# Two low-rank expert layers with top-two token routing and a residual

A Trainium2 kernel in raw Bass, and a series of changes to it. Each change is traced through the code, then its result is given.

The kernel sends 1024 tokens of width 512, as eight tiles of 128, through two layers of low-rank experts and writes the result. The tensor engine transposes weights and tokens into six PSUM banks in the order given by `FILLS`. For each name in `SPLITS` the scalar engine stores a high part and counts `hi_ready`; the vector engine subtracts that part to get the low part and counts `lo_ready`, both in the order of `SPLITS`. `split_matmul` builds a product from three matmuls over high and low parts, while the vector engine computes the top-two gates as interleaved generators and the scalar engine supplies the exponentials. Semaphores such as `filled`, `emptied`, `H_ready`, `qp_ready` and `bp_ready` order the reuse of every bank and buffer across the engines.

## The inputs

The reference program's inputs, by name, type and shape:

~~~text
x: float32 [32, 32, 512]
itok_B_3_7: int32 [32]
itok_B_0_7: int32 [32]
L0_cond_A: float32 [8, 512, 16]
L0_cond_B: float32 [8, 16, 512]
L0_ffn_W_base: float32 [512, 512]
L0_ffn_b_base: float32 [512]
L0_ffn_W_router: float32 [8, 512]
L0_ffn_A: float32 [8, 16, 512]
L0_ffn_B: float32 [8, 512, 16]
L1_cond_W: float32 [512, 512]
L1_cond_Wr: float32 [8, 512]
L1_cond_A: float32 [8, 16, 512]
L1_cond_B: float32 [8, 512, 16]
L1_ffn_A: float32 [4, 16, 512]
L1_ffn_B: float32 [4, 512, 16]
L1_ffn_Wr: float32 [4, 512]
~~~

## The kernel

This version passes the check below.

~~~python
from contextlib import ExitStack
import concourse.bass as bass
from concourse import mybir
P = 128
F32 = mybir.dt.float32
I32 = mybir.dt.int32
F32R = mybir.dt.float32r
BF16 = mybir.dt.bfloat16
ALU = mybir.AluOpType
ACT = mybir.ActivationFunctionType
AX_X = mybir.AxisListType.X
L0_SCALE = 32.0 / 16.0
L1_SCALE = 32.0 / 16.0
FFN_SCALE = 16.0 / 16.0 ** 0.5
LANG_BIAS = 5.0
TOP_K = 2.0
LEAST = 2.0 ** -126
def adaln_ffn_two_layers(nc, x, ids0, ids1, c0A, c0B, f0W, f0b, f0Wr, f0A, f0B, c1W, c1Wr, c1A, c1B, f1A, f1B, f1Wr, out):
    NB, S, D = x.shape
    N = NB * S
    TILES = N // P
    HALF = TILES // 2
    C = D // P
    E, R = c0B.shape[0], c0B.shape[1]
    ER = E * R
    E4 = f1A.shape[0]
    ER4 = E4 * R
    NPP = ER4 + E4
    N0 = ER + E
    NQ = ER + E + NPP
    TPB = 2
    GROUPS = [range(0, 4), range(4, 6), range(6, 8)]
    HALVES = [range(0, HALF), range(HALF, TILES)]
    assert ER == P and 2 * ER4 == P and D == 4 * P and TPB * NQ <= 512 and TILES == 8
    WARM = [8, 3, 0]
    FILLS = [["c0B", "x1", "x3", "small", "x5", "a0", "f1B", "b0", "b1", "b2", "m2"],
             ["x0", "x2", "f0A", "x4", "x7", "c1A", "a1", "m0", "m1"],
             ["fW0"], ["fW1"], ["fW2", "x6"], ["fW3", "f0B"]]
    COPIED = ["f0A", "small", "f0B", "c1A", "f1B", "b0", "b1", "b2"]
    SPLITS = ["c0B", "x0", "x1", "x2", "x3", "c0A", "fW0", "fW1", "fW2", "fW3", "H0", "M1", "x4", "x5", "x6", "x7", "f0B", "a0", "H1", "f1B", "a1", "m0",
              "m1", "m2"]
    with ExitStack() as ctx:
        def sb(name, shape, dt=F32):
            return ctx.enter_context(nc.sbuf_tensor(name, shape, dt))
        def bank(name):
            return ctx.enter_context(nc.psum_tensor(name, [P, 512], F32))
        def sem(name):
            return ctx.enter_context(nc.semaphore(name))
        def pair(name, shape):
            return sb(name + "_hi", shape, F32R), sb(name + "_lo", shape, F32R)
        x_sb = sb("x_sb", [P, TILES, D])
        c0B_sb = sb("c0B_sb", [P, D])
        c0A_sb = sb("c0A_sb", [P, E, C, R])
        f0W_sb = sb("f0W_sb", [P, C, D])
        f0A_sb = sb("f0A_sb", [P, D])
        f0Wr_sb = sb("f0Wr_sb", [E, D])
        f0b_sb = sb("f0b_sb", [C, P])
        f0B_sb = sb("f0B_sb", [P, E, C, R])
        c1W_sb = sb("c1W_sb", [P, C, D])
        c1Wr_sb = sb("c1Wr_sb", [E, D])
        c1A_sb = sb("c1A_sb", [P, D])
        c1B_sb = sb("c1B_sb", [P, E, C, R])
        pp_sb = sb("pp_sb", [NPP, D])
        f1B_sb = sb("f1B_sb", [P, E4, C, R])
        ids0_i = sb("ids0_i", [P, NB], I32)
        ids1_i = sb("ids1_i", [NB, 1], I32)
        c0A_er = sb("c0A_er", [P, C, E, R])
        f0B_er = sb("f0B_er", [P, C, E, R])
        c1B_er = sb("c1B_er", [P, C, E, R])
        f1B_er = sb("f1B_er", [P, C, E4, R])
        ident = sb("ident", [P, P])
        batch_of_token = sb("batch_of_token", [P, NB, S], BF16)
        part_i = sb("part_i", [P, 1], I32)
        part_f = sb("part_f", [P, 1])
        expert_i = sb("expert_i", [P, E], I32)
        expert_f = sb("expert_f", [P, E])
        at_least = sb("at_least", [P, E, E])
        ids0_f = sb("ids0_f", [P, NB])
        ids1_f = sb("ids1_f", [NB, 1])
        below = sb("below", [P, NB])
        mask0 = sb("mask0", [P, NB])
        lang_bias = sb("lang_bias", [P, E], BF16)
        c0BT = pair("c0BT", [P, C, ER])
        c0A_split = pair("c0A", [P, C, E, R])
        f0WT = pair("f0WT", [P, C, D])
        f0T_narrow = sb("f0T_narrow", [P, C, N0])
        M1 = pair("M1", [P, D])
        M1_narrow = sb("M1_narrow", [P, N0])
        f0BT = pair("f0BT", [P, D])
        bcol = sb("bcol", [P, C])
        ppT = sb("ppT", [P, C, NPP])
        Q = sb("Q", [P, C, NQ])
        c1BP = sb("c1BP", [P, NPP])
        f1BT_hi2 = sb("f1BT_hi2", [P, D], F32R)
        f1BT_lo = sb("f1BT_lo", [ER4, D], F32R)
        BT_full = sb("BT_full", [P, D])
        xT = sb("xT", [P, C, N])
        xTs = pair("xTs", [P, C, N])
        H_full = sb("H_full", [P, N])
        H = pair("H", [P, N])
        logits = sb("logits", [P, 2, HALF, E])
        top = sb("top", [P, 2, HALF])
        shifted = sb("shifted", [P, 2, HALF, E])
        expd = sb("expd", [P, 2, HALF, E])
        ahead = sb("ahead", [P, 2, HALF, E, E])
        before = sb("before", [P, 2, HALF, E, E], BF16)
        rank = sb("rank", [P, 2, HALF, E])
        picked = sb("picked", [P, 2, HALF, E])
        total = sb("total", [P, 2, HALF])
        inv = sb("inv", [P, 2, HALF])
        gated = sb("gated", [P, TILES, ER])
        gatedT = pair("gatedT", [P, N])
        gatedT1 = sb("gatedT1", [P, N])
        mixedT = sb("mixedT", [P, N], F32R)
        out_sb = sb("out_sb", [P, TILES, D])
        wide = [bank("w0"), bank("w1")]
        cbank = [bank(f"c{i}") for i in range(TILES // TPB)]
        tbank = [bank("t0"), bank("t1"), *cbank]
        ld = {k: sem("ld_" + k) for k in ("c0B", "x01", "x23", "xh1", "c0A", "f0W", "f0A", "small", "router", "ids",
                                          "f0B", "c1W", "c1A", "c1B", "f1B", "pp")}
        filled = [sem(f"filled{k}") for k in range(len(FILLS))]
        emptied = [sem(f"emptied{k}") for k in range(len(FILLS))]
        hi_ready = sem("hi_ready")
        lo_ready = sem("lo_ready")
        consts_made = sem("consts_made")
        repacked = sem("repacked")
        pool_step = sem("pool_step")
        setup_step = sem("setup_step")
        lang_ready = sem("lang_ready")
        h0_done = sem("h0_done")
        H_ready = sem("H_ready")
        m1_wide_done = sem("m1_wide_done")
        m1_narrow_done = sem("m1_narrow_done")
        log0_done = sem("log0_done")
        narrow_ready = sem("narrow_ready")
        qp_done = sem("qp_done")
        qp_ready = sem("qp_ready")
        bp_done = sem("bp_done")
        bp_ready = sem("bp_ready")
        xT_ready = sem("xT_ready")
        shifted_ready = sem("shifted_ready")
        exp_ready = sem("exp_ready")
        gated_ready = sem("gated_ready")
        x1T_done = sem("x1T_done")
        x1T_ready = sem("x1T_ready")
        log1_done = sem("log1_done")
        mid_done = sem("mid_done")
        y_done = sem("y_done")
        y_out = sem("y_out")
        tile6_out = sem("tile6_out")
        stored = sem("stored")
        dve_step = sem("dve_step")
        x_tok = x.rearrange("b s d -> (b s) d").rearrange("(i p) d -> p i d", p=P)
        out_tok = out.rearrange("b s d -> (b s) d").rearrange("(i p) d -> p i d", p=P)
        def er_rows(w):
            return w.rearrange("e r d -> (e r) d")
        def four_rows(w):
            return w.rearrange("e (p j) r -> p e (j r)", j=C)
        def o4(ap):
            return ap.rearrange("q (p j) -> q j p", j=C)
        def fill_bank(name):
            return next(k for k, fills in enumerate(FILLS) if name in fills)
        def fill_count(name):
            return FILLS[fill_bank(name)].index(name) + 1
        def copied_count(name):
            return sum(k in COPIED for k in FILLS[fill_bank(name)][:fill_count(name)])
        def split_count(name):
            return SPLITS.index(name) + 1
        def cols(ap, n, at=0):
            return ap[:, at:at + C * n].rearrange("p (c n) -> p c n", n=n)
        def tokens(tiles):
            return slice(tiles[0] * P, (tiles[-1] + 1) * P)
        def er(w, j):
            return w[:, j, :, :].rearrange("p e r -> p (e r)")
        def x1T_bank(h, j):
            return [cbank[2 * h], cbank[2 * h + 1], wide[0], wide[1]][j]
        def y_bank(i):
            return [*wide, *cbank[0:3], *wide, cbank[0]][i]
        WR_AT, B_AT, PP_AT = C * E, 2 * C * E, 2 * C * E + C
        block = ctx.enter_context(nc.Block())
        @block.sync
        def _(sp):
            sp.dma_start(c0B_sb[:, :], er_rows(c0B)).then_inc(ld["c0B"], 16)
            sp.dma_start(x_sb[:, 0:2, :], x_tok[:, 0:2, :]).then_inc(ld["x01"], 16)
            sp.dma_start(x_sb[:, 2:4, :], x_tok[:, 2:4, :]).then_inc(ld["x23"], 16)
            sp.dma_start(f0W_sb[:, :, :], f0W.rearrange("(k p) d -> p k d", p=P)).then_inc(ld["f0W"], 16)
            sp.dma_start(f0A_sb[:, :], er_rows(f0A)).then_inc(ld["f0A"], 16)
            sp.dma_start(c0A_sb[:, :, :, :].rearrange("p e j r -> p e (j r)"), four_rows(c0A)).then_inc(ld["c0A"], 16)
            sp.dma_start(c1Wr_sb[:, :], c1Wr).then_inc(ld["small"], 16)
            sp.dma_start(f0b_sb[:, :], f0b.rearrange("(c p) -> c p", p=P)).then_inc(ld["small"], 16)
            sp.dma_start(pp_sb[0:ER4, :], er_rows(f1A)).then_inc(ld["pp"], 16)
            sp.dma_start(pp_sb[ER4:NPP, :], f1Wr).then_inc(ld["pp"], 16)
            sp.dma_start(x_sb[:, HALF:TILES, :], x_tok[:, HALF:TILES, :]).then_inc(ld["xh1"], 16)
            sp.dma_start(f0B_sb[:, :, :, :].rearrange("p e j r -> p e (j r)"), four_rows(f0B)).then_inc(ld["f0B"], 16)
            sp.dma_start(c1A_sb[:, :], er_rows(c1A)).then_inc(ld["c1A"], 16)
            sp.dma_start(c1W_sb[:, :, :], c1W.rearrange("(p j) d -> p j d", j=C)).then_inc(ld["c1W"], 16)
            sp.dma_start(c1B_sb[:, :, :, :].rearrange("p e j r -> p e (j r)"), four_rows(c1B)).then_inc(ld["c1B"], 16)
            sp.dma_start(f1B_sb[:, :, :, :].rearrange("p e j r -> p e (j r)"), four_rows(f1B)).then_inc(ld["f1B"], 16)
            for i in range(TILES):
                if i == 6:
                    sp.wait_ge(tile6_out, 1)
                else:
                    sp.wait_ge(y_out, i + 1 if i < 6 else i)
                sp.dma_start(out_tok[:, i, :], out_sb[:, i, :]).then_inc(stored, 16)
            sp.wait_ge(stored, 16 * TILES)
        @block.gpsimd
        def _(pool):
            nc.gpsimd.memset(ident[:, :], 0.0).then_inc(pool_step, 1)
            pool.wait_ge(pool_step, 1)
            nc.gpsimd.affine_select(out=ident[:, :], in_=ident[:, :], compare_op=ALU.not_equal, fill=1.0, base=0,
                                    pattern=[[-1, P]], channel_multiplier=1).then_inc(consts_made, 1)
            nc.gpsimd.iota(part_i[:, :], pattern=[[0, 1]], base=0, channel_multiplier=1).then_inc(consts_made, 1)
            nc.gpsimd.iota(expert_i[:, :], pattern=[[1, E]], base=0, channel_multiplier=0).then_inc(consts_made, 1)
            nc.gpsimd.memset(at_least[:, :, :], 0.0).then_inc(pool_step, 1)
            pool.wait_ge(pool_step, 2)
            nc.gpsimd.affine_select(out=at_least[:, :, :], in_=at_least[:, :, :], compare_op=ALU.is_gt, fill=LEAST,
                                    base=0, pattern=[[1, E], [-1, E]], channel_multiplier=0).then_inc(consts_made, 1)
            def repack(k, src, dst):
                pool.wait_ge(ld[k], 16)
                nc.gpsimd.tensor_copy(dst[:, :, :, :], src[:, :, :, :].rearrange("p e j r -> p j e r")).then_inc(repacked, 1)
            def x_full(i):
                s = slice(i * P, (i + 1) * P)
                pool.wait_ge(lo_ready, split_count(f"x{i}"))
                nc.gpsimd.tensor_tensor(xT[:, :, s], xTs[0][:, :, s].bitcast(F32), xTs[1][:, :, s].bitcast(F32),
                                        ALU.add).then_inc(xT_ready, 1)
            repack("c0A", c0A_sb, c0A_er)
            for i in range(HALF):
                x_full(i)
            nc.gpsimd.memset(batch_of_token[:, :, :], 0.0).then_inc(pool_step, 1)
            pool.wait_ge(pool_step, 3)
            nc.gpsimd.affine_select(out=batch_of_token[:, :, :], in_=batch_of_token[:, :, :], compare_op=ALU.not_equal,
                                    fill=1.0, base=0, pattern=[[-1, NB], [0, S]],
                                    channel_multiplier=1).then_inc(consts_made, 1)
            repack("f0B", f0B_sb, f0B_er)
            repack("c1B", c1B_sb, c1B_er)
            repack("f1B", f1B_sb, f1B_er)
            for i in range(HALF, TILES):
                x_full(i)
        @block.scalar
        def _(act):
            act.dma_start(ids0_i[:, :], ids0.rearrange("(a b) -> a b", a=1).to_broadcast([P, NB])).then_inc(ld["ids"], 16)
            act.dma_start(ids1_i[:, :], ids1.rearrange("(b a) -> b a", a=1)).then_inc(ld["ids"], 16)
            act.dma_start(f0Wr_sb[:, :], f0Wr).then_inc(ld["router"], 16)
            exps_done = [0]
            def exps(e, tiles):
                slot = 0 if e == E else 1
                exps_done[0] += 1
                act.wait_ge(shifted_ready, exps_done[0])
                n = len(tiles)
                nc.scalar.activation(expd[:, slot, 0:n, 0:e], shifted[:, slot, 0:n, 0:e],
                                     ACT.Exp).then_inc(exp_ready, 1)
            def take(name):
                act.wait_ge(filled[fill_bank(name)], fill_count(name))
                return tbank[fill_bank(name)]
            def free(name, ins):
                ins.then_inc(emptied[fill_bank(name)], 1)
            def x_tile(i):
                t = take(f"x{i}")
                nc.scalar.copy(xTs[0][:, :, i * P:(i + 1) * P], cols(t, P)).then_inc(hi_ready, 1)
            def H_half(h):
                s = tokens(HALVES[h])
                act.wait_ge(H_ready, h + 1)
                nc.scalar.copy(H[0][:, s], H_full[:, s]).then_inc(hi_ready, 1)
            def gated_T(name, tiles):
                t = take(name)
                nc.scalar.copy(gatedT[0][:, tokens(tiles)], t[:, 0:len(tiles) * P]).then_inc(hi_ready, 1)
            def mixed_T(name, tiles):
                t = take(name)
                nc.scalar.copy(mixedT[0:ER4, tokens(tiles)], t[0:ER4, 0:len(tiles) * P]).then_inc(hi_ready, 1)
            def gated_T1(name, tiles):
                t = take(name)
                free(name, nc.scalar.copy(gatedT1[:, tokens(tiles)], t[:, 0:len(tiles) * P]))
            def emit(i):
                act.wait_ge(y_done, i + 1)
                nc.scalar.copy(out_sb[:, i, :], y_bank(i)[:, :]).then_inc(y_out, 1)
            t = take("c0B")
            nc.scalar.copy(c0BT[0][:, :, :], cols(t, ER)).then_inc(hi_ready, 1)
            for i in range(HALF):
                x_tile(i)
            act.wait_ge(ld["c0A"], 16)
            nc.scalar.copy(c0A_split[0][:, :, :, :], c0A_sb[:, :, :, :].rearrange("p e j r -> p j e r")).then_inc(hi_ready, 1)
            for j in range(C):
                t = take(f"fW{j}")
                nc.scalar.copy(f0WT[0][:, j, :], t[:, :]).then_inc(hi_ready, 1)
            H_half(0)
            t = take("small")
            nc.scalar.copy(f0T_narrow[:, :, ER:N0], cols(t, E))
            nc.scalar.copy(bcol[:, :], t[:, B_AT:PP_AT])
            nc.scalar.copy(ppT[:, :, :], cols(t, NPP, PP_AT))
            free("small", nc.scalar.copy(Q[:, :, ER:ER + E], cols(t, E, WR_AT)))
            act.wait_ge(m1_wide_done, 1)
            nc.scalar.copy(M1[0][:, :], wide[1][:, :]).then_inc(hi_ready, 1)
            act.wait_ge(m1_narrow_done, 1)
            nc.scalar.copy(M1_narrow[:, :], cbank[3][:, 0:N0]).then_inc(narrow_ready, 1)
            x_tile(4)
            x_tile(5)
            exps(E, HALVES[0])
            x_tile(6)
            x_tile(7)
            t = take("f0B")
            free("f0B", nc.scalar.activation(o4(BT_full[:, :]), cols(t, P), ACT.Copy, scale=L0_SCALE))
            act.wait_ge(emptied[fill_bank("f0B")], copied_count("f0B"))
            nc.scalar.copy(f0BT[0][:, :], BT_full[:, :]).then_inc(hi_ready, 1)
            act.wait_ge(qp_done, 1)
            nc.scalar.copy(Q[:, :, ER + E:NQ], cols(wide[1], NPP)).then_inc(qp_ready, 1)
            gated_T("a0", HALVES[0])
            H_half(1)
            t = take("c1A")
            free("c1A", nc.scalar.copy(Q[:, :, 0:ER], cols(t, ER)))
            act.wait_ge(lo_ready, split_count("f0B"))
            t = take("f1B")
            free("f1B", nc.scalar.activation(o4(BT_full[0:ER4, :]), cols(t[0:ER4, :], P), ACT.Copy, scale=FFN_SCALE))
            act.wait_ge(emptied[fill_bank("f1B")], copied_count("f1B"))
            nc.scalar.copy(f1BT_hi2[ER4:P, :], BT_full[0:ER4, :])
            nc.scalar.copy(f1BT_hi2[0:ER4, :], BT_full[0:ER4, :]).then_inc(hi_ready, 1)
            act.wait_ge(bp_done, 1)
            nc.scalar.activation(c1BP[:, :], wide[0][:, 0:NPP], ACT.Copy, scale=L1_SCALE).then_inc(bp_ready, 1)
            exps(E, HALVES[1])
            gated_T("a1", HALVES[1])
            exps(E, GROUPS[0])
            gated_T1("b0", GROUPS[0])
            exps(E4, GROUPS[0])
            exps(E, GROUPS[1])
            gated_T1("b1", GROUPS[1])
            exps(E, GROUPS[2])
            mixed_T("m0", GROUPS[0])
            exps(E4, GROUPS[1])
            gated_T1("b2", GROUPS[2])
            mixed_T("m1", GROUPS[1])
            exps(E4, GROUPS[2])
            for i in range(4):
                emit(i)
            mixed_T("m2", GROUPS[2])
            emit(4)
            emit(5)
            emit(7)
        @block.vector
        def _(dve):
            steps = [0]
            gates_done = [0]
            def count(ins):
                steps[0] += 1
                ins.then_inc(dve_step, 1)
                return steps[0]
            def take(name):
                dve.wait_ge(filled[fill_bank(name)], fill_count(name))
                return tbank[fill_bank(name)]
            def free(name, ins):
                ins.then_inc(emptied[fill_bank(name)], 1)
            def low(name, lo, full, hi):
                dve.wait_ge(hi_ready, split_count(name))
                return nc.vector.tensor_tensor(lo, full, hi.bitcast(F32), ALU.subtract).then_inc(lo_ready, 1)
            def low_T(name, lo, hi, n, rows=P):
                t = tbank[fill_bank(name)]
                low(name, lo, cols(t[0:rows, :], n) if len(lo.shape) == 3 else t[0:rows, 0:n], hi)
            def x_tile(i):
                s = slice(i * P, (i + 1) * P)
                low_T(f"x{i}", xTs[1][:, :, s], xTs[0][:, :, s], P)
            def H_half(h):
                s = tokens(HALVES[h])
                nb = NB // 2
                dve.wait_ge(h0_done, h + 1)
                m = mask0[:, h * nb:(h + 1) * nb].unsqueeze(2).to_broadcast([P, nb, S])
                nc.vector.tensor_tensor(H_full[:, s].rearrange("p (b s) -> p b s", s=S),
                                        wide[0][:, :].rearrange("p (b s) -> p b s", s=S), m, ALU.mult).then_inc(H_ready, 1)
            def H_low(h):
                s = tokens(HALVES[h])
                low(f"H{h}", H[1][:, s], H_full[:, s], H[0][:, s])
            def interleave(*jobs):
                jobs = list(jobs)
                while jobs:
                    jobs = [job for job in jobs if next(job, "over") != "over"]
            def gate(slot, tiles, e, w, log_at, h_at):
                n = len(tiles)
                lg = logits[:, slot, 0:n, 0:e]
                ah = ahead[:, slot, 0:n, 0:e, 0:e]
                bf = before[:, slot, 0:n, 0:e, 0:e]
                sh = shifted[:, slot, 0:n, 0:e]
                ex = expd[:, slot, 0:n, 0:e]
                pk = picked[:, slot, 0:n, 0:e]
                tot = total[:, slot, 0:n]
                banks = [(k, cbank[tiles[k] // TPB][:, 0:TPB * w].rearrange("p (t n) -> p t n", n=w))
                         for k in range(0, n, TPB)]
                for k, b in banks:
                    at = count(nc.vector.tensor_copy(lg[:, k:k + TPB, :], b[:, :, log_at:log_at + e]))
                yield
                dve.wait_ge(dve_step, at)
                topped = count(nc.vector.tensor_reduce(top[:, slot, 0:n], lg, axis=AX_X, op=ALU.max))
                at = count(nc.vector.tensor_tensor(ah, lg.unsqueeze(2).to_broadcast([P, n, e, e]),
                                                   lg.unsqueeze(3).to_broadcast([P, n, e, e]), ALU.subtract))
                dve.wait_ge(dve_step, topped)
                nc.vector.tensor_tensor(sh, lg, top[:, slot, 0:n].unsqueeze(2).to_broadcast([P, n, e]),
                                        ALU.subtract).then_inc(shifted_ready, 1)
                yield
                dve.wait_ge(dve_step, at)
                at = count(nc.vector.tensor_tensor(bf, ah, at_least[:, 0:e, 0:e].unsqueeze(1).to_broadcast([P, n, e, e]),
                                                   ALU.is_ge))
                yield
                dve.wait_ge(dve_step, at)
                at = count(nc.vector.tensor_reduce(rank[:, slot, 0:n, 0:e], bf, axis=AX_X, op=ALU.add))
                yield
                gates_done[0] += 1
                dve.wait_ge(exp_ready, gates_done[0])
                dve.wait_ge(dve_step, at)
                at = count(nc.vector.scalar_tensor_tensor(out=pk, in0=rank[:, slot, 0:n, 0:e], scalar=TOP_K, in1=ex,
                                                          op0=ALU.is_lt, op1=ALU.mult))
                yield
                dve.wait_ge(dve_step, at)
                at = count(nc.vector.reduce_sum(tot, pk, axis=AX_X))
                yield
                dve.wait_ge(dve_step, at)
                at = count(nc.vector.reciprocal(inv[:, slot, 0:n], tot))
                yield
                dve.wait_ge(dve_step, at)
                for k in range(n):
                    b = banks[k // TPB][1]
                    last = nc.vector.scalar_tensor_tensor(
                        out=gated[:, tiles[k], 0:e * R].rearrange("p (e r) -> p e r", r=R),
                        in0=pk[:, k, :].unsqueeze(2).to_broadcast([P, e, R]), scalar=inv[:, slot, k:k + 1],
                        in1=b[:, k % TPB, h_at:h_at + e * R].rearrange("p (e r) -> p e r", r=R),
                        op0=ALU.mult, op1=ALU.mult)
                last.then_inc(gated_ready, 1)
            def x1T_half(h):
                s = tokens(HALVES[h])
                dve.wait_ge(xT_ready, HALF * (h + 1))
                for j in range(C):
                    dve.wait_ge(x1T_done, h * C + j + 1)
                    nc.vector.scalar_tensor_tensor(out=xT[:, j, s], in0=x1T_bank(h, j)[:, :], scalar=bcol[:, j:j + 1],
                                                   in1=xT[:, j, s], op0=ALU.add, op1=ALU.add).then_inc(x1T_ready, 1)
                    yield
            def gated_low(name, tiles):
                s = tokens(tiles)
                low_T(name, gatedT[1][:, s], gatedT[0][:, s], len(tiles) * P)
            def mixed_low(name, tiles):
                s = tokens(tiles)
                low_T(name, mixedT[ER4:P, s], mixedT[0:ER4, s], len(tiles) * P, ER4)
            def gate0(h):
                dve.wait_ge(log0_done, h + 1)
                yield from gate(0, HALVES[h], E, N0, ER, 0)
            def gate1(g):
                dve.wait_ge(log1_done, g + 1)
                yield from gate(0, GROUPS[g], E, NQ, ER, 0)
            def gate2(g):
                dve.wait_ge(mid_done, g + 1)
                yield from gate(1, GROUPS[g], E4, NQ, ER + E + ER4, ER + E)
            nc.vector.memset(lang_bias[:, :], 0.0).then_inc(setup_step, 1)
            dve.wait_ge(consts_made, 3)
            nc.vector.tensor_copy(part_f[:, :], part_i[:, :]).then_inc(setup_step, 1)
            nc.vector.tensor_copy(expert_f[:, :], expert_i[:, :]).then_inc(setup_step, 1)
            low_T("c0B", c0BT[1][:, :, :], c0BT[0][:, :, :], ER)
            for i in range(HALF):
                x_tile(i)
            dve.wait_ge(ld["ids"], 32)
            nc.vector.tensor_copy(ids0_f[:, :], ids0_i[:, :]).then_inc(setup_step, 1)
            nc.vector.tensor_copy(ids1_f[:, :], ids1_i[:, :]).then_inc(setup_step, 1)
            dve.wait_ge(setup_step, 5)
            nc.vector.tensor_scalar(mask0[:, :], ids0_f[:, :], -float(R), part_f[:, 0:1], ALU.mult,
                                    ALU.add).then_inc(setup_step, 1)
            nc.vector.tensor_scalar(lang_bias[0:NB, :], expert_f[0:NB, :], ids1_f[:, 0:1], LANG_BIAS, ALU.is_equal,
                                    ALU.mult).then_inc(lang_ready, 1)
            dve.wait_ge(setup_step, 6)
            nc.vector.tensor_single_scalar(below[:, :], mask0[:, :], float(R) - 0.5, op=ALU.is_lt).then_inc(setup_step, 1)
            dve.wait_ge(setup_step, 7)
            nc.vector.scalar_tensor_tensor(out=mask0[:, :], in0=mask0[:, :], scalar=-0.5, in1=below[:, :], op0=ALU.is_gt,
                                           op1=ALU.mult).then_inc(setup_step, 1)
            dve.wait_ge(setup_step, 8)
            low("c0A", c0A_split[1][:, :, :, :], c0A_sb[:, :, :, :].rearrange("p e j r -> p j e r"), c0A_split[0][:, :, :, :])
            H_half(0)
            for j in range(C):
                low_T(f"fW{j}", f0WT[1][:, j, :], f0WT[0][:, j, :], D)
            H_low(0)
            t = take("f0A")
            free("f0A", nc.vector.tensor_copy(f0T_narrow[:, :, 0:ER], cols(t, ER)))
            low("M1", M1[1][:, :], wide[1][:, :], M1[0][:, :])
            x_tile(4)
            x_tile(5)
            dve.wait_ge(consts_made, 4)
            interleave(gate0(0))
            x_tile(6)
            x_tile(7)
            low("f0B", f0BT[1][:, :], BT_full[:, :], f0BT[0][:, :])
            gated_low("a0", HALVES[0])
            H_half(1)
            H_low(1)
            low("f1B", f1BT_lo[:, :], BT_full[0:ER4, :], f1BT_hi2[0:ER4, :])
            interleave(x1T_half(0), gate0(1))
            gated_low("a1", HALVES[1])
            interleave(gate1(0))
            interleave(x1T_half(1))
            interleave(gate2(0))
            interleave(gate1(1))
            second = gate1(2)
            for _ in range(3):
                next(second)
            interleave(second, gate2(1))
            mixed_low("m0", GROUPS[0])
            interleave(gate2(2))
            mixed_low("m1", GROUPS[1])
            mixed_low("m2", GROUPS[2])
            dve.wait_ge(y_done, 7)
            nc.vector.tensor_copy(out_sb[:, 6, :], y_bank(6)[:, :]).then_inc(tile6_out, 1)
        @block.tensor
        def _(pe):
            def fill(name):
                k, n = fill_bank(name), fill_count(name)
                if n > 1:
                    before = FILLS[k][n - 2]
                    if before in COPIED:
                        pe.wait_ge(emptied[k], copied_count(before))
                    else:
                        pe.wait_ge(lo_ready, split_count(before))
                return tbank[fill_bank(name)]
            def done(name, ins):
                ins.then_inc(filled[fill_bank(name)], 1)
            def transposes(dst, n, src):
                for c in range(n):
                    s = src(c)
                    k, m = s.shape
                    last = nc.tensor.transpose(dst[0:m, c * k:(c + 1) * k], s, ident[0:k, 0:k])
                return last
            def split_matmul(dst, a, b, start, stop, skip=False):
                nc.tensor.matmul(dst, a[0], b[1], start=start, stop=False, skip_group_check=skip)
                nc.tensor.matmul(dst, a[0], b[0], start=False, stop=False, skip_group_check=skip)
                return nc.tensor.matmul(dst, a[1], b[0], start=False, stop=stop, skip_group_check=skip)
            def part(p, *idx):
                return p[0][idx], p[1][idx]
            def x_tile(i):
                n = f"x{i}"
                done(n, transposes(fill(n), C, lambda c: x_sb[:, i, c * P:(c + 1) * P]))
            def h0(h, tiles):
                pe.wait_ge(lo_ready, split_count(f"x{tiles[-1]}"))
                at = (tiles[0] - HALVES[h][0]) * P
                for c in range(C):
                    last = split_matmul(wide[0][:, at:at + len(tiles) * P], part(c0BT, slice(None), c),
                                        part(xTs, slice(None), c, tokens(tiles)), c == 0, c == C - 1, True)
                if tiles[-1] == HALVES[h][-1]:
                    last.then_inc(h0_done, 1)
            def warm(n):
                for _ in range(n):
                    nc.tensor.transpose(wide[1][:, 0:P], ident[:, :], ident[:, :])
            def log0(h):
                pe.wait_ge(H_ready, h + 1)
                for i in HALVES[h]:
                    o = (i % TPB) * N0
                    last = nc.tensor.matmul(cbank[i // TPB][:, o:o + N0], H_full[:, i * P:(i + 1) * P], M1_narrow[:, :],
                                            start=True, stop=True, skip_group_check=True)
                last.then_inc(log0_done, 1)
            def gated_T(name, n, tiles, rows=ER):
                pe.wait_ge(gated_ready, n)
                done(name, transposes(fill(name), len(tiles), lambda k: gated[:, tiles[k], 0:rows]))
            def x1T(h, chunks):
                s = tokens(HALVES[h])
                pe.wait_ge(lo_ready, split_count(f"a{h}"))
                for j in chunks:
                    b = x1T_bank(h, j)[:, :]
                    w = slice(j * P, (j + 1) * P)
                    split_matmul(b, part(M1, slice(None), w), part(H, slice(None), s), True, False)
                    split_matmul(b, part(f0BT, slice(None), w), part(gatedT, slice(None), s), False, True).then_inc(x1T_done, 1)
            def log1_part(tiles, chunks):
                for c in chunks:
                    pe.wait_ge(x1T_ready, tiles[0] // HALF * C + max(c + 1, 2 if len(tiles) > TPB or tiles[0] % HALF else 1))
                    for i in tiles:
                        o = (i % TPB) * NQ
                        nc.tensor.matmul(cbank[i // TPB][:, o:o + NQ], xT[:, c, i * P:(i + 1) * P], Q[:, c, :],
                                         start=(c == 0 and i % TPB == 0), stop=False, skip_group_check=True)
            def log1_bias(tiles):
                for i in tiles:
                    o = (i % TPB) * NQ + ER
                    last = nc.tensor.matmul(cbank[i // TPB][:, o:o + E],
                                            batch_of_token[:, i * (P // S):(i + 1) * (P // S), :].rearrange("p b s -> p (b s)"),
                                            lang_bias[:, :], start=False, stop=True, skip_group_check=True)
                last.then_inc(log1_done, 1)
            def mid(g):
                pe.wait_ge(emptied[fill_bank(f"b{g}")], copied_count(f"b{g}"))
                for i in GROUPS[g]:
                    o = (i % TPB) * NQ + ER + E
                    last = nc.tensor.matmul(cbank[i // TPB][:, o:o + NPP], gatedT1[:, i * P:(i + 1) * P], c1BP[:, :],
                                            start=False, stop=True, skip_group_check=True)
                last.then_inc(mid_done, 1)
            def y_back(tiles):
                for i in tiles:
                    if i > 4:
                        pe.wait_ge(y_out, i - 4)
                    for c in range(C):
                        nc.tensor.matmul(y_bank(i)[:, c * P:(c + 1) * P], xT[:, c, i * P:(i + 1) * P], ident[:, :],
                                         is_transpose=True, start=(c == 0), stop=False, skip_group_check=True)
            def y(g, tiles):
                pe.wait_ge(lo_ready, split_count(f"m{g}"))
                for i in tiles:
                    b = y_bank(i)
                    s = slice(i * P, (i + 1) * P)
                    nc.tensor.matmul(b[:, :], mixedT[:, s], f1BT_hi2[:, :], start=False, stop=False, skip_group_check=True)
                    nc.tensor.matmul(b[:, :], mixedT[0:ER4, s], f1BT_lo[:, :], start=False, stop=True,
                                     skip_group_check=True).then_inc(y_done, 1)
            pe.wait_ge(consts_made, 1)
            warm(WARM[0])
            pe.wait_ge(ld["c0B"], 16)
            done("c0B", transposes(fill("c0B"), C, lambda c: c0B_sb[:, c * P:(c + 1) * P]))
            for i in range(HALF):
                if i % 2 == 0:
                    warm(WARM[1 + i // 2])
                    pe.wait_ge(ld[f"x{i}{i + 1}"], 16)
                x_tile(i)
            h0(0, range(0, TPB))
            h0(0, range(TPB, HALF))
            pe.wait_ge(ld["f0W"], 16)
            for j in range(C):
                n = f"fW{j}"
                done(n, transposes(fill(n), C, lambda k: o4(f0W_sb[:, k, :])[:, j, :]))
            pe.wait_ge(ld["f0A"], 16)
            done("f0A", transposes(fill("f0A"), C, lambda j: o4(f0A_sb[:, :])[:, j, :]))
            pe.wait_ge(ld["router"], 16)
            pe.wait_ge(ld["small"], 32)
            pe.wait_ge(ld["pp"], 32)
            b = fill("small")
            transposes(b, C, lambda j: o4(f0Wr_sb[:, :])[:, j, :])
            transposes(b[:, WR_AT:B_AT], C, lambda c: c1Wr_sb[:, c * P:(c + 1) * P])
            nc.tensor.transpose(b[:, B_AT:PP_AT], f0b_sb[:, :], ident[0:C, 0:C])
            done("small", transposes(b[:, PP_AT:PP_AT + C * NPP], C, lambda j: o4(pp_sb[:, :])[:, j, :]))
            for j in range(C):
                pe.wait_ge(lo_ready, split_count(f"fW{j}"))
                last = split_matmul(wide[1][:, :], (er(c0A_split[0], j), er(c0A_split[1], j)), part(f0WT, slice(None), j),
                                    j == 0, j == C - 1)
            last.then_inc(m1_wide_done, 1)
            pe.wait_ge(repacked, 1)
            for n in ("f0A", "small"):
                pe.wait_ge(emptied[fill_bank(n)], copied_count(n))
            for j in range(C):
                last = nc.tensor.matmul(cbank[3][:, 0:N0], er(c0A_er, j), f0T_narrow[:, j, :], start=(j == 0), stop=(j == C - 1))
            last.then_inc(m1_narrow_done, 1)
            pe.wait_ge(ld["xh1"], 16)
            x_tile(4)
            x_tile(5)
            pe.wait_ge(narrow_ready, 1)
            log0(0)
            x_tile(6)
            x_tile(7)
            pe.wait_ge(ld["c1W"], 16)
            pe.wait_ge(lo_ready, split_count("M1"))
            for c in range(C):
                for j in range(C):
                    last = nc.tensor.matmul(wide[1][:, c * NPP:(c + 1) * NPP], c1W_sb[:, j, c * P:(c + 1) * P], ppT[:, j, :],
                                            start=(j == 0), stop=(j == C - 1), skip_group_check=True)
            last.then_inc(qp_done, 1)
            gated_T("a0", 1, HALVES[0])
            pe.wait_ge(repacked, 2)
            done("f0B", transposes(fill("f0B"), C, lambda j: er(f0B_er, j)))
            h0(1, HALVES[1])
            pe.wait_ge(ld["c1A"], 16)
            done("c1A", transposes(fill("c1A"), C, lambda c: c1A_sb[:, c * P:(c + 1) * P]))
            pe.wait_ge(repacked, 4)
            done("f1B", transposes(fill("f1B"), C, lambda j: er(f1B_er, j)))
            log0(1)
            for j in range(C):
                last = nc.tensor.matmul(wide[0][:, 0:NPP], er(c1B_er, j), ppT[:, j, :], start=(j == 0), stop=(j == C - 1))
            last.then_inc(bp_done, 1)
            x1T(0, [0, 1])
            pe.wait_ge(qp_ready, 1)
            pe.wait_ge(bp_ready, 1)
            x1T(0, [2, 3])
            log1_part(GROUPS[0], [0, 1, 2])
            gated_T("a1", 2, HALVES[1])
            log1_part(GROUPS[0], [3])
            pe.wait_ge(consts_made, 5)
            pe.wait_ge(lang_ready, 1)
            log1_bias(GROUPS[0])
            x1T(1, [0, 1, 2])
            gated_T("b0", 3, GROUPS[0])
            x1T(1, [3])
            mid(0)
            log1_part(GROUPS[1], range(C))
            log1_bias(GROUPS[1])
            log1_part(GROUPS[2], range(C))
            log1_bias(GROUPS[2])
            gated_T("b1", 5, GROUPS[1])
            gated_T("m0", 4, GROUPS[0], ER4)
            mid(1)
            y_back(range(4))
            gated_T("b2", 6, GROUPS[2])
            mid(2)
            gated_T("m1", 7, GROUPS[1], ER4)
            y(0, range(4))
            y_back(GROUPS[1])
            gated_T("m2", 8, GROUPS[2], ER4)
            y_back(GROUPS[2])
            y(1, GROUPS[1])
            y(2, GROUPS[2])
_INS = ['x', 'itok_B_3_7', 'itok_B_0_7', 'L0_cond_A', 'L0_cond_B', 'L0_ffn_W_base', 'L0_ffn_b_base', 'L0_ffn_W_router',
        'L0_ffn_A', 'L0_ffn_B', 'L1_cond_W', 'L1_cond_Wr', 'L1_cond_A', 'L1_cond_B', 'L1_ffn_A', 'L1_ffn_B', 'L1_ffn_Wr']
_OUTS = [((32, 32, 512), 'float32')]
def kernel(**inputs):
    import numpy as _np
    import concourse.bacc as _bacc
    from concourse import mybir as _mybir
    from concourse.bass_utils import run_bass_kernel_spmd as _run
    nc = _bacc.Bacc("TRN2", target_bir_lowering=False, num_devices=1)
    arrays, args = {}, []
    for name in _INS:
        a = _np.ascontiguousarray(inputs[name])
        arrays[f"in_{name}_dram"] = a
        args.append(nc.dram_tensor(f"in_{name}_dram", a.shape, _mybir.dt.from_np(a.dtype), kind="ExternalInput").ap())
    for i, (shape, dtype) in enumerate(_OUTS):
        dt = _mybir.dt.from_np(_np.dtype(dtype))
        args.append(nc.dram_tensor(f"out_{i}_dram", shape, dt, kind="ExternalOutput").ap())
    adaln_ffn_two_layers(nc, *args)
    r = _run(nc, [arrays], core_ids=[0])
    got = tuple(r.results[0][f"out_{i}_dram"] for i in range(len(_OUTS)))
    return got[0]
~~~

## The check

Each version is built for the chip and then run in the instruction-level simulator with its race detector on. The run must end, and the outputs must be finite and agree with the reference within bounds. A version can fail by a data race (a PSUM bank conflict among them), a semaphore race, a deadlock, NaN or inf, wrong values, a read of memory that it has not written, or a refusal by the build. The simulator fills memory that was never written with NaN and refuses most reads of bytes that still belong to an earlier tile.

## Change 1, to the kernel above

~~~diff
--- before.py
+++ after.py
@@ -33,11 +33,11 @@
     HALVES = [range(0, HALF), range(HALF, TILES)]
     assert ER == P and 2 * ER4 == P and D == 4 * P and TPB * NQ <= 512 and TILES == 8
     WARM = [8, 3, 0]
-    FILLS = [["c0B", "x1", "x3", "small", "x5", "a0", "f1B", "b0", "b1", "b2", "m2"],
-             ["x0", "x2", "f0A", "x4", "x7", "c1A", "a1", "m0", "m1"],
-             ["fW0"], ["fW1"], ["fW2", "x6"], ["fW3", "f0B"]]
+    FILLS = [["c0B", "x3", "small", "x5", "a0", "f1B", "b0", "b1", "b2", "m2"],
+             ["x0", "f0A", "x4", "x7", "c1A", "a1", "m0", "m1"],
+             ["x1", "fW0"], ["x2", "fW1"], ["fW2", "x6"], ["fW3", "f0B"]]
     COPIED = ["f0A", "small", "f0B", "c1A", "f1B", "b0", "b1", "b2"]
-    SPLITS = ["c0B", "x0", "x1", "x2", "x3", "c0A", "fW0", "fW1", "fW2", "fW3", "H0", "M1", "x4", "x5", "x6", "x7", "f0B", "a0", "H1", "f1B", "a1", "m0",
+    SPLITS = ["c0B", "x0", "x1", "x2", "x3", "fW0", "c0A", "fW1", "fW2", "fW3", "H0", "M1", "x4", "x5", "x6", "x7", "f0B", "a0", "H1", "f1B", "a1", "m0",
               "m1", "m2"]
     with ExitStack() as ctx:
         def sb(name, shape, dt=F32):
@@ -257,6 +257,9 @@
             def x_tile(i):
                 t = take(f"x{i}")
                 nc.scalar.copy(xTs[0][:, :, i * P:(i + 1) * P], cols(t, P)).then_inc(hi_ready, 1)
+            def f0W_chunk(j):
+                t = take(f"fW{j}")
+                nc.scalar.copy(f0WT[0][:, j, :], t[:, :]).then_inc(hi_ready, 1)
             def H_half(h):
                 s = tokens(HALVES[h])
                 act.wait_ge(H_ready, h + 1)
@@ -277,11 +280,11 @@
             nc.scalar.copy(c0BT[0][:, :, :], cols(t, ER)).then_inc(hi_ready, 1)
             for i in range(HALF):
                 x_tile(i)
+            f0W_chunk(0)
             act.wait_ge(ld["c0A"], 16)
             nc.scalar.copy(c0A_split[0][:, :, :, :], c0A_sb[:, :, :, :].rearrange("p e j r -> p j e r")).then_inc(hi_ready, 1)
-            for j in range(C):
-                t = take(f"fW{j}")
-                nc.scalar.copy(f0WT[0][:, j, :], t[:, :]).then_inc(hi_ready, 1)
+            for j in range(1, C):
+                f0W_chunk(j)
             H_half(0)
             t = take("small")
             nc.scalar.copy(f0T_narrow[:, :, ER:N0], cols(t, E))
@@ -356,6 +359,13 @@
             def x_tile(i):
                 s = slice(i * P, (i + 1) * P)
                 low_T(f"x{i}", xTs[1][:, :, s], xTs[0][:, :, s], P)
+            def x_tiles(*tiles):
+                for i in tiles:
+                    yield
+                    yield
+                    x_tile(i)
+            def f0W_low(j):
+                low_T(f"fW{j}", f0WT[1][:, j, :], f0WT[0][:, j, :], D)
             def H_half(h):
                 s = tokens(HALVES[h])
                 nb = NB // 2
@@ -450,6 +460,7 @@
             low_T("c0B", c0BT[1][:, :, :], c0BT[0][:, :, :], ER)
             for i in range(HALF):
                 x_tile(i)
+            f0W_low(0)
             dve.wait_ge(ld["ids"], 32)
             nc.vector.tensor_copy(ids0_f[:, :], ids0_i[:, :]).then_inc(setup_step, 1)
             nc.vector.tensor_copy(ids1_f[:, :], ids1_i[:, :]).then_inc(setup_step, 1)
@@ -466,8 +477,8 @@
             dve.wait_ge(setup_step, 8)
             low("c0A", c0A_split[1][:, :, :, :], c0A_sb[:, :, :, :].rearrange("p e j r -> p j e r"), c0A_split[0][:, :, :, :])
             H_half(0)
-            for j in range(C):
-                low_T(f"fW{j}", f0WT[1][:, j, :], f0WT[0][:, j, :], D)
+            for j in range(1, C):
+                f0W_low(j)
             H_low(0)
             t = take("f0A")
             free("f0A", nc.vector.tensor_copy(f0T_narrow[:, :, 0:ER], cols(t, ER)))
@@ -475,9 +486,7 @@
             x_tile(4)
             x_tile(5)
             dve.wait_ge(consts_made, 4)
-            interleave(gate0(0))
-            x_tile(6)
-            x_tile(7)
+            interleave(gate0(0), x_tiles(6, 7))
             low("f0B", f0BT[1][:, :], BT_full[:, :], f0BT[0][:, :])
             gated_low("a0", HALVES[0])
             H_half(1)
@@ -527,6 +536,9 @@
             def x_tile(i):
                 n = f"x{i}"
                 done(n, transposes(fill(n), C, lambda c: x_sb[:, i, c * P:(c + 1) * P]))
+            def f0W_T(j):
+                n = f"fW{j}"
+                done(n, transposes(fill(n), C, lambda k: o4(f0W_sb[:, k, :])[:, j, :]))
             def h0(h, tiles):
                 pe.wait_ge(lo_ready, split_count(f"x{tiles[-1]}"))
                 at = (tiles[0] - HALVES[h][0]) * P
@@ -602,11 +614,11 @@
                     pe.wait_ge(ld[f"x{i}{i + 1}"], 16)
                 x_tile(i)
             h0(0, range(0, TPB))
+            pe.wait_ge(ld["f0W"], 16)
+            f0W_T(0)
             h0(0, range(TPB, HALF))
-            pe.wait_ge(ld["f0W"], 16)
-            for j in range(C):
-                n = f"fW{j}"
-                done(n, transposes(fill(n), C, lambda k: o4(f0W_sb[:, k, :])[:, j, :]))
+            for j in range(1, C):
+                f0W_T(j)
             pe.wait_ge(ld["f0A"], 16)
             done("f0A", transposes(fill("f0A"), C, lambda j: o4(f0A_sb[:, :])[:, j, :]))
             pe.wait_ge(ld["router"], 16)
@@ -642,9 +654,9 @@
                     last = nc.tensor.matmul(wide[1][:, c * NPP:(c + 1) * NPP], c1W_sb[:, j, c * P:(c + 1) * P], ppT[:, j, :],
                                             start=(j == 0), stop=(j == C - 1), skip_group_check=True)
             last.then_inc(qp_done, 1)
-            gated_T("a0", 1, HALVES[0])
             pe.wait_ge(repacked, 2)
             done("f0B", transposes(fill("f0B"), C, lambda j: er(f0B_er, j)))
+            gated_T("a0", 1, HALVES[0])
             h0(1, HALVES[1])
             pe.wait_ge(ld["c1A"], 16)
             done("c1A", transposes(fill("c1A"), C, lambda c: c1A_sb[:, c * P:(c + 1) * P]))
~~~

The change moves `x1` and `x2` to other banks, takes `fW0` ahead of `c0A`, interleaves `x_tiles(6, 7)` with `gate0(0)`, and transposes `f0B` before `a0`. Two things are to be checked: whether `x_tiles` waits on `hi_ready` only after `gate0(0)` has issued its `shifted_ready` increment, and whether the M1 matmuls read `c0A_split` only after both halves are written.

`x_tiles` yields twice before each tile, so `interleave` reaches `x_tile(6)` in its third round and `x_tile(7)` in its fifth. `gate0(0)` issues the subtraction that increments `shifted_ready` in round two. The scalar block runs `exps(E, HALVES[0])`, which awaits that increment, before it copies `x6` and `x7`. The increment is queued ahead of both `hi_ready` waits, so no circle forms.

The new `SPLITS` gives `fW0` count 6 and `c0A` count 7, and the scalar and vector blocks issue them in that order. Before the M1 loop the tensor engine's highest `lo_ready` wait is 5, for `x3`. At j = 0, `pe.wait_ge(lo_ready, split_count(f"fW{j}"))` awaits 6, a level that needs only six high copies and six subtractions.

The seventh scalar copy writes `c0A_split[0]` and is itself held by `ld["c0A"]`. The first matmul of `split_matmul` reads `a[0]`, that buffer, unordered with the write, which is a data race. The third matmul's `a[1]` is equally unordered but is read later; at j = 1 the awaited 8 covers both.

Verdict: it fails with a data race.

Result: the version failed with a data race.

~~~text
RaceCondition: Single-core race (core 0)
READ(c0A_hi) without proper synchronization with prior op WRITE(c0A_hi) which is Activation instruction #10, but this READ is only synchronized with Activation instructions through #9.
Prior Instruction I-146 : ACT TensorCopy wait:S[ld_c0A]>=16 out=[dt.float32r@c0A_hi_set:[[512, 128], [1, 512]]] in=[dt.float32@c0A_sb_set:[[512, 128], [16, 4], [64, 8], [1, 16]]]  update:S[hi_ready]++1
Current Instruction I-615 :  PE Matmult wait:S[lo_ready]>=6 out=[dt.float32@w1_set:[[512, 128], [1, 512]]] in=[dt.float32r@f0WT_lo_set:[[2048, 128], [1, 512]], dt.float32r@c0A_hi_set:[[512, 128], [1, 128]]] start_tensor_calc=True stop_tensor_calc=False tile_size=(128, 128) tile_position=(0, 0) 
~~~

## Change 2, to the kernel above

~~~diff
--- before.py
+++ after.py
@@ -33,11 +33,11 @@
     HALVES = [range(0, HALF), range(HALF, TILES)]
     assert ER == P and 2 * ER4 == P and D == 4 * P and TPB * NQ <= 512 and TILES == 8
     WARM = [8, 3, 0]
-    FILLS = [["c0B", "x1", "x3", "small", "x5", "a0", "f1B", "b0", "b1", "b2", "m2"],
-             ["x0", "x2", "f0A", "x4", "x7", "c1A", "a1", "m0", "m1"],
-             ["fW0"], ["fW1"], ["fW2", "x6"], ["fW3", "f0B"]]
+    FILLS = [["c0B", "x3", "small", "x5", "a0", "f1B", "b0", "b1", "b2", "m2"],
+             ["x0", "f0A", "x4", "x7", "c1A", "a1", "m0", "m1"],
+             ["x1", "fW0"], ["x2", "fW1"], ["fW2", "x6"], ["fW3", "f0B"]]
     COPIED = ["f0A", "small", "f0B", "c1A", "f1B", "b0", "b1", "b2"]
-    SPLITS = ["c0B", "x0", "x1", "x2", "x3", "c0A", "fW0", "fW1", "fW2", "fW3", "H0", "M1", "x4", "x5", "x6", "x7", "f0B", "a0", "H1", "f1B", "a1", "m0",
+    SPLITS = ["c0B", "x0", "x1", "x2", "x3", "fW0", "c0A", "fW1", "fW2", "fW3", "H0", "M1", "x4", "x5", "x6", "x7", "f0B", "a0", "H1", "f1B", "a1", "m0",
               "m1", "m2"]
     with ExitStack() as ctx:
         def sb(name, shape, dt=F32):
@@ -257,6 +257,9 @@
             def x_tile(i):
                 t = take(f"x{i}")
                 nc.scalar.copy(xTs[0][:, :, i * P:(i + 1) * P], cols(t, P)).then_inc(hi_ready, 1)
+            def f0W_chunk(j):
+                t = take(f"fW{j}")
+                nc.scalar.copy(f0WT[0][:, j, :], t[:, :]).then_inc(hi_ready, 1)
             def H_half(h):
                 s = tokens(HALVES[h])
                 act.wait_ge(H_ready, h + 1)
@@ -277,11 +280,11 @@
             nc.scalar.copy(c0BT[0][:, :, :], cols(t, ER)).then_inc(hi_ready, 1)
             for i in range(HALF):
                 x_tile(i)
+            f0W_chunk(0)
             act.wait_ge(ld["c0A"], 16)
             nc.scalar.copy(c0A_split[0][:, :, :, :], c0A_sb[:, :, :, :].rearrange("p e j r -> p j e r")).then_inc(hi_ready, 1)
-            for j in range(C):
-                t = take(f"fW{j}")
-                nc.scalar.copy(f0WT[0][:, j, :], t[:, :]).then_inc(hi_ready, 1)
+            for j in range(1, C):
+                f0W_chunk(j)
             H_half(0)
             t = take("small")
             nc.scalar.copy(f0T_narrow[:, :, ER:N0], cols(t, E))
@@ -356,6 +359,13 @@
             def x_tile(i):
                 s = slice(i * P, (i + 1) * P)
                 low_T(f"x{i}", xTs[1][:, :, s], xTs[0][:, :, s], P)
+            def x_tiles(*tiles):
+                for i in tiles:
+                    yield
+                    yield
+                    x_tile(i)
+            def f0W_low(j):
+                low_T(f"fW{j}", f0WT[1][:, j, :], f0WT[0][:, j, :], D)
             def H_half(h):
                 s = tokens(HALVES[h])
                 nb = NB // 2
@@ -450,6 +460,7 @@
             low_T("c0B", c0BT[1][:, :, :], c0BT[0][:, :, :], ER)
             for i in range(HALF):
                 x_tile(i)
+            f0W_low(0)
             dve.wait_ge(ld["ids"], 32)
             nc.vector.tensor_copy(ids0_f[:, :], ids0_i[:, :]).then_inc(setup_step, 1)
             nc.vector.tensor_copy(ids1_f[:, :], ids1_i[:, :]).then_inc(setup_step, 1)
@@ -466,8 +477,8 @@
             dve.wait_ge(setup_step, 8)
             low("c0A", c0A_split[1][:, :, :, :], c0A_sb[:, :, :, :].rearrange("p e j r -> p j e r"), c0A_split[0][:, :, :, :])
             H_half(0)
-            for j in range(C):
-                low_T(f"fW{j}", f0WT[1][:, j, :], f0WT[0][:, j, :], D)
+            for j in range(1, C):
+                f0W_low(j)
             H_low(0)
             t = take("f0A")
             free("f0A", nc.vector.tensor_copy(f0T_narrow[:, :, 0:ER], cols(t, ER)))
@@ -475,9 +486,7 @@
             x_tile(4)
             x_tile(5)
             dve.wait_ge(consts_made, 4)
-            interleave(gate0(0))
-            x_tile(6)
-            x_tile(7)
+            interleave(gate0(0), x_tiles(6, 7))
             low("f0B", f0BT[1][:, :], BT_full[:, :], f0BT[0][:, :])
             gated_low("a0", HALVES[0])
             H_half(1)
@@ -527,6 +536,9 @@
             def x_tile(i):
                 n = f"x{i}"
                 done(n, transposes(fill(n), C, lambda c: x_sb[:, i, c * P:(c + 1) * P]))
+            def f0W_T(j):
+                n = f"fW{j}"
+                done(n, transposes(fill(n), C, lambda k: o4(f0W_sb[:, k, :])[:, j, :]))
             def h0(h, tiles):
                 pe.wait_ge(lo_ready, split_count(f"x{tiles[-1]}"))
                 at = (tiles[0] - HALVES[h][0]) * P
@@ -602,11 +614,11 @@
                     pe.wait_ge(ld[f"x{i}{i + 1}"], 16)
                 x_tile(i)
             h0(0, range(0, TPB))
+            pe.wait_ge(ld["f0W"], 16)
+            f0W_T(0)
             h0(0, range(TPB, HALF))
-            pe.wait_ge(ld["f0W"], 16)
-            for j in range(C):
-                n = f"fW{j}"
-                done(n, transposes(fill(n), C, lambda k: o4(f0W_sb[:, k, :])[:, j, :]))
+            for j in range(1, C):
+                f0W_T(j)
             pe.wait_ge(ld["f0A"], 16)
             done("f0A", transposes(fill("f0A"), C, lambda j: o4(f0A_sb[:, :])[:, j, :]))
             pe.wait_ge(ld["router"], 16)
@@ -617,6 +629,7 @@
             transposes(b[:, WR_AT:B_AT], C, lambda c: c1Wr_sb[:, c * P:(c + 1) * P])
             nc.tensor.transpose(b[:, B_AT:PP_AT], f0b_sb[:, :], ident[0:C, 0:C])
             done("small", transposes(b[:, PP_AT:PP_AT + C * NPP], C, lambda j: o4(pp_sb[:, :])[:, j, :]))
+            pe.wait_ge(lo_ready, split_count("c0A"))
             for j in range(C):
                 pe.wait_ge(lo_ready, split_count(f"fW{j}"))
                 last = split_matmul(wide[1][:, :], (er(c0A_split[0], j), er(c0A_split[1], j)), part(f0WT, slice(None), j),
@@ -642,9 +655,9 @@
                     last = nc.tensor.matmul(wide[1][:, c * NPP:(c + 1) * NPP], c1W_sb[:, j, c * P:(c + 1) * P], ppT[:, j, :],
                                             start=(j == 0), stop=(j == C - 1), skip_group_check=True)
             last.then_inc(qp_done, 1)
-            gated_T("a0", 1, HALVES[0])
             pe.wait_ge(repacked, 2)
             done("f0B", transposes(fill("f0B"), C, lambda j: er(f0B_er, j)))
+            gated_T("a0", 1, HALVES[0])
             h0(1, HALVES[1])
             pe.wait_ge(ld["c1A"], 16)
             done("c1A", transposes(fill("c1A"), C, lambda c: c1A_sb[:, c * P:(c + 1) * P]))
~~~

The change rebanks `x1` and `x2`, moves `fW0` before `c0A`, interleaves `x_tiles(6, 7)` with `gate0(0)`, swaps `f0B` with `a0`, and adds a `lo_ready` wait before the M1 matmuls. Two things are to be checked: whether that wait covers both halves of `c0A_split`, and whether each refill of the banks holding `x1` and `x2` follows their last read.

In the new `SPLITS`, `split_count("c0A")` is 7. The first seven `hi_ready` increments of the scalar block are `c0B`, `x0` to `x3`, `fW0` and `c0A`, and the vector block's `lo_ready` increments follow the same list. The vector subtraction for `c0A` awaits `hi_ready` of 7, then writes `c0A_split[1]` and makes `lo_ready` 7. The Trainium skill, "PSUM — Partial Sum Buffer", states that both queues are strict FIFO. A `lo_ready` of 7 therefore means that the high half and then the low half are stored, and the tensor engine awaits it before j = 0.

`x1` and `x2` now come first in `FILLS[2]` and `FILLS[3]`, which are `cbank[0]` and `cbank[1]`; `warm` writes only `wide[1]`. Refilling them with `fW0` and `fW1` makes `fill` await `lo_ready` of 3 and 4. Those increments belong to the subtractions, each of which reads its bank after the scalar copy. The next writer of the two banks, `log0(0)`, follows the M1 loop, which has awaited 10, past the last reads of `fW0` and `fW1`.

Verdict: it passes the check.

Result: the version passed the check.

## Change 3, to the kernel above

~~~diff
--- before.py
+++ after.py
@@ -642,19 +642,21 @@
                     last = nc.tensor.matmul(wide[1][:, c * NPP:(c + 1) * NPP], c1W_sb[:, j, c * P:(c + 1) * P], ppT[:, j, :],
                                             start=(j == 0), stop=(j == C - 1), skip_group_check=True)
             last.then_inc(qp_done, 1)
-            gated_T("a0", 1, HALVES[0])
             pe.wait_ge(repacked, 2)
             done("f0B", transposes(fill("f0B"), C, lambda j: er(f0B_er, j)))
             h0(1, HALVES[1])
+            gated_T("a0", 1, HALVES[0])
             pe.wait_ge(ld["c1A"], 16)
             done("c1A", transposes(fill("c1A"), C, lambda c: c1A_sb[:, c * P:(c + 1) * P]))
-            pe.wait_ge(repacked, 4)
-            done("f1B", transposes(fill("f1B"), C, lambda j: er(f1B_er, j)))
-            log0(1)
+            pe.wait_ge(H_ready, 2)
+            pe.wait_ge(repacked, 3)
             for j in range(C):
                 last = nc.tensor.matmul(wide[0][:, 0:NPP], er(c1B_er, j), ppT[:, j, :], start=(j == 0), stop=(j == C - 1))
             last.then_inc(bp_done, 1)
+            log0(1)
             x1T(0, [0, 1])
+            pe.wait_ge(repacked, 4)
+            done("f1B", transposes(fill("f1B"), C, lambda j: er(f1B_er, j)))
             pe.wait_ge(qp_ready, 1)
             pe.wait_ge(bp_ready, 1)
             x1T(0, [2, 3])
~~~

The change reorders the tensor engine's `a0`, `f1B`, `log0(1)` and `c1B_er` work, and adds a wait on `H_ready` while splitting the `repacked` waits. Two things are to be checked: whether the `c1B_er` matmuls overwrite `wide[0]` only after `H_half(1)` has read it, and whether the later `f1B` fill leaves no circular wait through `bp_ready`.

`h0(1, HALVES[1])` leaves its sums in `wide[0]` and raises `h0_done` to 2. The vector engine's `H_half(1)` awaits that, reads all of `wide[0]`, and raises `H_ready` to 2 on that same instruction. The tensor engine now runs `pe.wait_ge(H_ready, 2)` before the first `c1B_er` matmul, whose `start=True` overwrites `wide[0][:, 0:NPP]`. `H_half(1)` stands behind `gated_low("a0", HALVES[0])`, and the `a0` transposes are queued before this wait, so it can be met. The data of `c1B_er` is the third repack, which `repacked` of 3 covers.

For `bp_ready`, the scalar block first takes `f1B`, then awaits `bp_done`, then writes `c1BP`. The tensor engine issues the `bp_done` matmuls, then `log0(1)`, `x1T(0, [0, 1])` and the `f1B` fill, and only then awaits `bp_ready`. That fill needs `repacked` of 4 and `lo_ready` of 18, the count of `a0`. Pool supplies the first from `ld["f1B"]`; the vector engine supplies the second before `H_half(1)`. Neither needs `c1BP`, so the chain runs one way: `f1B`, `c1BP`, `bp_ready`, `x1T(0, [2, 3])`.

Verdict: it passes the check.

Result: the version passed the check.

## Change 4, to the kernel above

~~~diff
--- before.py
+++ after.py
@@ -257,6 +257,9 @@
             def x_tile(i):
                 t = take(f"x{i}")
                 nc.scalar.copy(xTs[0][:, :, i * P:(i + 1) * P], cols(t, P)).then_inc(hi_ready, 1)
+            def f0W_chunk(j):
+                t = take(f"fW{j}")
+                nc.scalar.copy(f0WT[0][:, j, :], t[:, :]).then_inc(hi_ready, 1)
             def H_half(h):
                 s = tokens(HALVES[h])
                 act.wait_ge(H_ready, h + 1)
@@ -277,11 +280,11 @@
             nc.scalar.copy(c0BT[0][:, :, :], cols(t, ER)).then_inc(hi_ready, 1)
             for i in range(HALF):
                 x_tile(i)
+            f0W_chunk(0)
             act.wait_ge(ld["c0A"], 16)
             nc.scalar.copy(c0A_split[0][:, :, :, :], c0A_sb[:, :, :, :].rearrange("p e j r -> p j e r")).then_inc(hi_ready, 1)
-            for j in range(C):
-                t = take(f"fW{j}")
-                nc.scalar.copy(f0WT[0][:, j, :], t[:, :]).then_inc(hi_ready, 1)
+            for j in range(1, C):
+                f0W_chunk(j)
             H_half(0)
             t = take("small")
             nc.scalar.copy(f0T_narrow[:, :, ER:N0], cols(t, E))
~~~

The change makes the scalar engine copy `fW0` before `c0A`, through a new helper `f0W_chunk`, and leaves `SPLITS` and the other engines as they were. Two things are to be checked: whether `take("fW0")` waits on nothing that itself needs the `c0A` copy, and whether the `hi_ready` count awaited by `low("c0A", ...)` implies that `c0A_split[0]` is written.

`take("fW0")` awaits `filled[2]` of 1. The tensor engine fills that bank for the first time, so `fill` adds no wait. Ahead of it stand `ld["f0W"]` and the two `h0(0, ...)` calls, which await `lo_ready` of 3 and 5. Those counts belong to `x1` and `x3` and need five high copies, all placed before `f0W_chunk(0)`. The scalar engine can pass this point without the `c0A` copy.

`SPLITS` still gives `c0A` count 6 and `fW0` count 7, but the scalar block now makes its sixth `hi_ready` increment on the copy of `fW0` and its seventh on the copy of `c0A`. The vector engine's `low("c0A", ...)` awaits 6, which the `fW0` copy satisfies. The line `act.wait_ge(ld["c0A"], 16)` comes after that copy, so a count of 6 carries no word of the load. Besides `hi_ready`, the vector block's earlier waits are `consts_made`, `ld["ids"]` and `setup_step`.

The subtraction reads `c0A_sb`, its first input, while the DMA into it may be in flight: a data race. Its second input, `c0A_split[0]`, may be unwritten by the same miscount, but stands behind the first.

Verdict: it fails with a data race.

Result: the version failed with a data race.

~~~text
RaceCondition: Single-core race (core 0)
READ(c0A_sb) without proper synchronization with prior op WRITE(c0A_sb) that updates ld_c0A to 16, but this READ only waited on ld_c0A >= 0. The prior op is SDMA packets on HWDGE queue of SP (qSPDynamicHW) engines 0,1,2,3,4,5,6,7,8,9,10,11,12,13,14,15 (#5 on engine 0).
Prior Instruction I-57 :  SP DMACopy out=[dt.float32@c0A_sb_set:[[512, 128], [64, 8], [1, 64]]] in=[dt.float32@in_L0_cond_A_dram_set:[[64, 128], [8192, 8], [1, 64]]] queue=qSPDynamicHW mode=Copy oob_is_err=True cce_op=AluOpType.bypass single_packet=False ant_dge_precooked=True  update:S[ld_c0A]+=16
[cut]
~~~
